# A change to a kernel

A Trainium2 kernel in raw Bass. Each change is traced through the code before it is run; then its result is given, and at the end why.

## The inputs

From the reference program:

~~~python
kernel_name = 'mk_conv_seq_d4_conv_nchw256_r4_bf6723'
~~~

The reference program's inputs, by name, type and shape:

~~~text
x: float32 [16, 64, 32, 32]
L0_conv_w_qkv: float32 [768, 64]
L0_conv_w_proj: float32 [64, 256]
L0_conv_b_proj: float32 [64]
L0_conv_g1: float32 [64]
L0_conv_beta1: float32 [64]
L0_conv_g2: float32 [64]
L0_conv_beta2: float32 [64]
L0_conv_w1: float32 [256, 64]
L0_conv_b1: float32 [256]
L0_conv_w2: float32 [64, 256]
L0_conv_b2: float32 [64]
L1_conv_w1: float32 [64, 64, 3, 3]
L1_conv_g1: float32 [64]
L1_conv_b1: float32 [64]
L1_conv_m1: float32 [64]
L1_conv_v1: float32 [64]
L1_conv_w2: float32 [64, 64, 3, 3]
L1_conv_g2: float32 [64]
L1_conv_b2: float32 [64]
L1_conv_m2: float32 [64]
L1_conv_v2: float32 [64]
L2_conv_weight: float32 [1, 64, 1, 1]
L2_conv_bias: float32 [1, 64, 1, 1]
L3_conv_ln_w: float32 [64]
L3_conv_ln_b: float32 [64]
L3_conv_W_in: float32 [256, 64]
L3_conv_conv_w: float32 [128, 4]
L3_conv_conv_b: float32 [128]
L3_conv_W_x: float32 [36, 128]
L3_conv_W_dt: float32 [128, 4]
L3_conv_b_dt: float32 [128]
L3_conv_A_log: float32 [128, 16]
L3_conv_Dp: float32 [128]
L3_conv_W_out: float32 [64, 128]
~~~

## The kernel

This version passes the check below. Parts that the changes do not touch are left out, as marked.

~~~python
from contextlib import ExitStack
import concourse.bass as bass
from concourse import mybir
ALU = mybir.AluOpType
ACT = mybir.ActivationFunctionType
F32 = mybir.dt.float32
BF16 = mybir.dt.bfloat16
AX_X = mybir.AxisListType.X
P = 128
NB, C, IMG = 16, 64, 32
S = IMG * IMG
HALF = S // 2
# ... lines 13 to 18 left out
GROUPS = HEADS // GH
SCALE = float(DH) ** -0.5
KB = S // P
# ... lines 22 to 24 left out
def layer_norm_phase(nc, sem, x_d, gain, shift, mean_m, out_d):
    with ExitStack() as ctx:
        sb = lambda name, shape, dt=F32: ctx.enter_context(nc.sbuf_tensor(name, shape, dt))
# ... lines 28 to 59 left out
        def _(pe):
            pe.wait_ge(consts_in, 3 * DMA)
            with pe.Fori(0, ROUNDS) as i:
                for u in range(FLIGHT):
                    pe.wait_ge(x_in[u // 2], 2 * (i + 1) * DMA)
                    pe.wait_ge(ln_done, FLIGHT * i + u + 1)
                    for h in range(2):
                        m = nc.tensor.matmul(stats[u][:, h * HALF:(h + 1) * HALF], mm[:], x[:, u, h * HALF:(h + 1) * HALF],
                                             start=True, stop=True)
                    m.then_inc(mean_done, 1)
                for u in range(FLIGHT):
                    pe.wait_ge(sq_done, FLIGHT * i + u + 1)
                    for h in range(2):
                        m = nc.tensor.matmul(stats[u][:, h * HALF:(h + 1) * HALF], mm[:], sq[:, u, h * HALF:(h + 1) * HALF],
# ... lines 74 to 76 left out
        def _(act):
# ... lines 78 to 80 left out
            with act.Fori(0, ROUNDS) as i:
# ... lines 82 to 84 left out
                for u in range(FLIGHT):
# ... lines 86 to 89 left out
                    nc.scalar.activation(rstd[:, u, :], rstd[:, u, :], ACT.Exp, scale=-0.5).then_inc(rstd_done, 1)
        @block.vector
        def _(dve):
            nc.vector.memset(eps[:], EPS).then_inc(eps_set, 1)
            dve.sem_inc(xc_done, FLIGHT)
            dve.sem_inc(xhat_done, FLIGHT)
            dve.wait_ge(consts_in, 3 * DMA)
            with dve.Fori(0, ROUNDS) as i:
                for u in range(FLIGHT):
                    dve.wait_ge(mean_done, FLIGHT * i + u + 1)
                    nc.vector.tensor_tensor(xc[:, u, :], x[:, u, :], stats[u][:], ALU.subtract).then_inc(xc_done, 1)
                for u in range(FLIGHT):
                    dve.wait_ge(rstd_done, FLIGHT * i + u + 1)
                    dve.wait_ge(xn_free, FLIGHT * i + u + 1)
                    nc.vector.tensor_tensor(xn[:, u, :], xc[:, u, :], rstd[:, u, :], ALU.mult).then_inc(xhat_done, 1)
                    dve.wait_ge(xhat_done, FLIGHT * i + u + 1 + FLIGHT)
                    nc.vector.tensor_scalar(xn[:, u, :], xn[:, u, :], gb[:, 0:1], gb[:, 1:2], ALU.mult, ALU.add).then_inc(xn_done, 1)
        @block.gpsimd
        def _(pool):
            pool.sem_inc(xn_free, FLIGHT)
            with pool.Fori(0, ROUNDS) as i:
                for u in range(FLIGHT):
                    pool.wait_ge(xn_done, FLIGHT * i + u + 1)
                    pool.dma_start(ov[bass.ds(FLIGHT * i + u, 1)].rearrange("a p s -> (a p) s"), xn[:, u, :])\
                        .then_inc(stored[u // 2], DMA)
                    if u % 2:
                        pool.wait_ge(stored[u // 2], 2 * (i + 1) * DMA)
                        pool.sem_inc(xn_free, 2)
def attention_phase(nc, sem, xn_d, wqkvT, ident_bf, attn_d):
    NG = NB * GROUPS
    STEPS = 2 * KB
    LATE = 5
    POOL_ADDS = (1, 2, 4, 6, 7)
    ONTO, ADDED, ADDED_BEFORE = 3, 5, 6
    SUMMED = len(POOL_ADDS)
# ... lines 125 to 133 stand in the diff
        ahead = kind in MADE_AHEAD or (kind == "turn" and which == 0) or (kind == "max" and s >= LATE)
        if stage == "lead":
            return ahead
        return not ahead if stage == "last" else True
    def period_units(stage):
        found, at = [], 0
        for s in range(STEPS):
            plan = [("max", h) for h in (0, 1)] + extra.get(s, []) + [("max", h) for h in (2, 3)]
            for kind, which in plan:
                if executed(stage, kind, which, s):
                    found.append((s, kind, which, at % SLOTS))
                at += 1
        return found
    UNITS = {stage: period_units(stage) for stage in ("lead", "first", "mid", "last")}
    N_MAX = {stage: sum(u[1] == "max" for u in us) for stage, us in UNITS.items()}
    N_EXTRA = {stage: len(us) - N_MAX[stage] for stage, us in UNITS.items()}
    def stage_before(stage, grp):
        if stage == "first":
            return "lead"
        return "first" if isinstance(grp, int) and grp == 1 else "mid"
    def counted_before(n, grp):
        if isinstance(grp, int) and grp <= 0:
            return n["lead"] * (grp + 1)
        return n["lead"] + n["first"] + n["mid"] * (grp - 1)
    def unit_count(stage, grp, unit):
        is_max = unit[1] == "max"
        same = [u for u in UNITS[stage] if (u[1] == "max") == is_max]
        return counted_before(N_MAX if is_max else N_EXTRA, grp) + same.index(unit) + 1
    def unit_of(stage, kind, which, s=None):
        return next(u for u in UNITS[stage] if u[1:3] == (kind, which) and s in (None, u[0]))
    def same_bank_before(stage, grp, unit):
        at = UNITS[stage].index(unit)
        for u in reversed(UNITS[stage][:at]):
            if u[3] == unit[3]:
                return stage, grp, u
        if stage == "lead":
            return None
        was = stage_before(stage, grp)
        return was, grp - 1, [u for u in UNITS[was] if u[3] == unit[3]][-1]
    with ExitStack() as ctx:
        sb = lambda name, shape, dt=F32: ctx.enter_context(nc.sbuf_tensor(name, shape, dt))
        ps = lambda name, shape: ctx.enter_context(nc.psum_tensor(name, shape, F32))
        xn = sb("at_xn", [P, S])
        w = sb("at_w", [P, 3 * INNER])
        ident = sb("at_ident", [P, P], BF16)
        ones = sb("at_ones", [P, P])
        ones_bf = sb("at_ones_bf", [P, P], BF16)
        QT = sb("at_QT", [P, 2, S])
        KT = sb("at_KT", [P, 2, S])
        QH = sb("at_QH", [P, 2, S], BF16)
        KH = sb("at_KH", [P, 2, S], BF16)
        V = sb("at_V", [P, 2, KB, P])
        probs = sb("at_probs", [P, KB, GH, HALF])
        prob_sums = sb("at_prob_sums", [P, 2, GH, HALF])
        pmax = sb("at_pmax", [P, KB, GH, 2])
# ... lines 189 to 195 stand in the diff
        O = ps("at_O", [P, HALF])
        names = ("consts_in", "consts_set", "xn_in", "max_ready", "max_done", "extra_ready", "extra_done", "cast_done",
                 "negm_done", "sc_ready", "exp_done", "pv_done", "pool_sums", "raw_done", "den_ready", "add_ready", "block_added", "lden_done",
                 "rden_done", "v_ready", "v_done", "od_free")
        (consts_in, consts_set, xn_in, max_ready, max_done, extra_ready, extra_done, cast_done, negm_done, sc_ready,
         exp_done, pv_done, pool_sums, raw_done, den_ready, add_ready, block_added, lden_done, rden_done,
         v_ready, v_done, od_free) = (sem(f"at_{n}") for n in names)
        att_stored = [sem(f"at_att_stored{n}") for n in range(2)]
        block = ctx.enter_context(nc.Block())
        def hs(h):
            return slice(h * HALF, (h + 1) * HALF)
        def blk(k):
            return slice(k * P, (k + 1) * P)
        def head(h):
            return slice(h * DH, (h + 1) * DH)
        CASTS = (("q", 0), ("k", 0), ("k", 1), ("q", 1))
        def casts(grp, kind, which):
            return 4 * (grp + 1) + CASTS.index((kind, which)) + 1
        def v_halves(grp, half):
            return 2 * (grp + 1) + half + 1
        def image_loop(eng, period):
            period(0, 0, "first")
            period(1, 1, "mid")
            with eng.Fori(0, 2) as i:
                for g in range((NB // 2 - 1) * GROUPS):
                    period((NB // 2 - 1) * GROUPS * i + GROUPS + g, g % GROUPS, "mid")
            period(NG - 2, 0, "mid")
            period(NG - 1, 1, "last")
        @block.sync
        def _(sp):
            for rows in (slice(0, C), slice(C, P)):
                sp.dma_start(w[rows, :], wqkvT).then_inc(consts_in, DMA)
            sp.dma_start(ident[:], ident_bf).then_inc(consts_in, DMA)
            def load_x(b):
                for rows in (slice(0, C), slice(C, P)):
                    sp.dma_start(xn[rows, :], xn_d[bass.ds(b, 1)].rearrange("a c s -> (a c) s")).then_inc(xn_in, DMA)
            def store(b, g, half):
                sp.wait_ge(od_free, 2 * (GROUPS * b + g) + half + 1)
                sp.dma_start(attn_d[bass.ds(b, 1), g * P:(g + 1) * P, hs(half)].rearrange("a c s -> (a c) s"),
                             att[:, half, :]).then_inc(att_stored[half], DMA)
            def image(b, stage):
                if stage != "first":
                    store(b - 1, 1, 1)
                if stage != "last":
                    at = "first" if stage == "first" else "mid"
                    sp.wait_ge(extra_ready, unit_count(at, GROUPS * b, unit_of(at, "q", 1)))
                    sp.wait_ge(v_ready, v_halves(GROUPS * b, 1))
                    load_x(b + 1)
                store(b, 0, 0)
                store(b, 0, 1)
                store(b, 1, 0)
            load_x(0)
            image(0, "first")
            with sp.Fori(0, 2) as i:
                for n in range(NB // 2 - 1):
                    image((NB // 2 - 1) * i + 1 + n, "mid")
            image(NB - 1, "last")
            store(NB - 1, 1, 1)
            for half in range(2):
                sp.wait_ge(att_stored[half], NG * DMA)
        @block.tensor
        def _(pe):
            pe.wait_ge(consts_in, 3 * DMA)
            pe.wait_ge(consts_set, 3)
            def wait_for_bank(stage, grp, unit):
                before = same_bank_before(stage, grp, unit)
                if before:
                    pe.wait_ge(max_done if before[2][1] == "max" else extra_done, unit_count(*before))
            def maxima(stage, grp, par, s, heads):
                later, quad = max_quad(s)
                if not executed(stage, "max", heads[0], s):
                    return
                p = par if later == 0 else 1 - par
                for kind, which, at in (("k", 0, 0), ("k", 1, 1), ("q", 1, KB)):
                    if quad == at and heads[0] == 0:
                        pe.wait_ge(cast_done, casts(grp + later - 1, kind, which))
                for h in heads:
                    unit = unit_of(stage, "max", h, s)
                    wait_for_bank(stage, grp, unit)
                    nc.tensor.matmul(ring[:, unit[3], :], QH[head(h), p, blk(quad // 2)], KH[head(h), p, hs(quad % 2)],
                                     start=True, stop=True).then_inc(max_ready, 1)
            def project(stage, grp, par, kind, half):
                if not executed(stage, kind, half, 0):
                    return
                if (kind, half) == ("q", 0) and par == 1:
                    pe.wait_ge(xn_in, (grp + 3) * DMA)
                unit = unit_of(stage, kind, half)
                wait_for_bank(stage, grp, unit)
                n = "qk".index(kind)
                rows = slice(n * C, (n + 1) * C)
                at = n * INNER + (1 - par) * P
                nc.tensor.matmul(ring[:, unit[3], :], w[rows, at:at + P], xn[rows, hs(half)],
                                 start=True, stop=True).then_inc(extra_ready, 1)
            def values_projected(stage, grp, par, half):
                if stage == "last":
                    return
                if stage == "lead" or (stage == "first" and half == 0):
# ... lines 293 to 299 stand in the diff
                    k = half * KB // 2 + n
                    m = nc.tensor.matmul(O[:, blk(n)], xn[rows, blk(k)], w[rows, at:at + P], start=True, stop=True)
                m.then_inc(v_ready, 1)
            def turn(stage, grp, half):
                if not executed(stage, "turn", half, 0):
                    return
                unit = unit_of(stage, "turn", half)
                wait_for_bank(stage, grp, unit)
                pe.wait_ge(negm_done, 2 * (grp + 1 - half) + half + 1)
                for k in range(KB // 2):
                    m = nc.tensor.matmul(ring[:, unit[3], blk(k)], negm[:, half * KB // 2 + k, :, :].rearrange("p h d -> p (h d)"),
                                         ident[:], start=True, stop=True)
                m.then_inc(extra_ready, 1)
            def denominator(src, start, stop):
# ... lines 314 to 321 stand in the diff
                pe.wait_ge(pool_sums, SUMMED * (of_half + 1))
                denominator(prob_sums[:, half, :, :], False, True).then_inc(den_ready, 1)
            def scores(stage, grp, par, s):
                half, kb = divmod(s, KB)
                for h in range(GH):
                    if h % 2 == 0 and not (stage == "first" and s == 0):
                        pe.wait_ge(exp_done, 2 * (STEPS * grp + s - 1) + h // 2 + 1)
                    nc.tensor.matmul(sc[:, h, :], KT[head(h), par, blk(kb)], QT[head(h), par, hs(half)], start=True, stop=False)
                    if kb == 0 and h == 1:
                        at = stage if half else stage_before(stage, grp)
                        pe.wait_ge(extra_done, unit_count(at, grp if half else grp - 1, unit_of(at, "turn", half)))
                    if h % 2:
                        for of in (h - 1, h):
                            row = slice(of * DH, of * DH + 1)
                            m = nc.tensor.matmul(sc[:, of, :], ones_bf[row, :], nrow[row, half, :], start=False, stop=True)
# ... lines 337 to 346 stand in the diff
                    m = nc.tensor.matmul(O[head(h), :], V[:, par, kb, head(h)], probs[:, kb, h, :],
                                         start=(kb == 0), stop=(kb == KB - 1))
                m.then_inc(pv_done, 1)
            def half_before(grp, par, half):
                return (grp, par, 0) if half else (grp - 1, 1 - par, 1)
            def period(grp, par, stage):
                for s in range(STEPS):
                    half, kb = divmod(s, KB)
                    closes = stage != "lead" and not (stage == "first" and half == 0)
                    was_grp, was_par, was_half = half_before(grp, par, half)
# ... lines 357 to 368 stand in the diff
                                values(stage, grp, par, half, k)
                            elif closes:
                                values(stage, was_grp, was_par, was_half, k)
# ... lines 372 to 383 stand in the diff
            image_loop(pe, period)
        @block.scalar
        def _(act):
# ... lines 387 to 392 stand in the diff
                if not (isinstance(grp, int) and grp == 0):
                    act.wait_ge(att_stored[half], grp * DMA)
                nc.scalar.activation(att[:, half, :], O[:], ACT.Copy).then_inc(raw_done, 1)
            def reciprocal(of_half):
                act.wait_ge(den_ready, of_half + 1)
                first = isinstance(of_half, int) and of_half == 0
                if not first:
# ... lines 400 to 408 stand in the diff
                                     ACT.Copy).then_inc(v_done, 1)
            def period(grp, par, stage):
                for s in range(STEPS):
                    half, kb = divmod(s, KB)
                    closes = stage != "lead" and not (stage == "first" and half == 0)
                    if stage != "lead":
                        if not (stage == "first" and half == 0):
                            act.wait_ge(pv_done, STEPS * grp + s - KB + 1)
                            if kb == 0 or kb in POOL_ADDS:
                                act.wait_ge(pool_sums, SUMMED * (2 * grp + half - 1) + POOL_ADDS.index(max(kb, 1)) + 1)
                            if kb == ONTO:
                                act.wait_ge(lden_done, 2 * grp + half)
                            if kb == ADDED:
                                act.wait_ge(block_added, DMA * (2 * grp + half))
                        for pair in range(2):
                            act.wait_ge(sc_ready, 2 * (STEPS * grp + s) + pair + 1)
                            two = slice(2 * pair, 2 * pair + 2)
                            nc.scalar.activation(probs[:, kb, two, :].rearrange("p h q -> p (h q)"),
                                                 sc[:, two, :].rearrange("p h q -> p (h q)"), ACT.Exp,
# ... lines 428 to 437 stand in the diff
                        unit = unit_of(stage, kind, which)
                        if kind == "turn":
                            take(stage, grp, unit, nrow[:, which, :])
                        else:
                            take(stage, grp, unit, {"q": QT, "k": KT}[kind][:, 1 - par, hs(which)])
                if stage == "last":
                    take_raw(grp, 1)
                    reciprocal(2 * NG - 1)
            period(-1, 1, "lead")
            image_loop(act, period)
        @block.vector
        def _(dve):
            nc.vector.memset(ones[:], 1.0).then_inc(consts_set, 1)
            nc.vector.memset(ones_bf[:], 1.0).then_inc(consts_set, 1)
            nc.vector.memset(negm[:], 0.0).then_inc(consts_set, 1)
            dve.wait_ge(consts_set, 3)
            def reduce(stage, grp, s, heads):
                if not executed(stage, "max", heads[0], s):
                    return
                _, quad = max_quad(s)
                for h in heads:
                    unit = unit_of(stage, "max", h, s)
                    dve.wait_ge(max_ready, unit_count(stage, grp, unit))
                    nc.vector.tensor_reduce(pmax[:, quad // 2, h, quad % 2:quad % 2 + 1], ring[:, unit[3], :], AX_X, ALU.max,
                                            negate=True).then_inc(max_done, 1)
            def combine(stage, grp, s, half):
                if not executed(stage, "turn", half, s):
                    return
                dve.wait_ge(max_done, unit_count(stage, grp, unit_of(stage, "max", 3, s)))
                four = slice(half * KB // 2, (half + 1) * KB // 2)
                nc.vector.tensor_reduce(negm[:, four, :, 0], pmax[:, four, :, :], AX_X, ALU.min).then_inc(negm_done, 1)
# ... lines 469 to 492 stand in the diff
                        combine(stage, grp, s, 0)
                if stage == "last":
                    normalise(grp, 1)
            period(-1, 1, "lead")
            image_loop(dve, period)
        @block.gpsimd
        def _(pool):
            def period(grp, par, stage):
                for half in range(2):
                    for n, k in enumerate(POOL_ADDS):
                        if k == ADDED_BEFORE:
                            pool.wait_ge(exp_done, 2 * (STEPS * grp + KB * half + ADDED) + 2)
                            pool.wait_ge(pv_done, STEPS * grp + KB * half + ONTO + 1)
                            if not (isinstance(grp, int) and grp == 0 and half == 0):
                                pool.wait_ge(block_added, DMA * (2 * grp + half))
                            pool.sem_inc(add_ready, 1)
                            pool.dma_start(probs[:, ONTO, :, :], probs[:, ADDED, :, :], accum_op=ALU.add).then_inc(block_added, DMA)
                        pool.wait_ge(exp_done, 2 * (STEPS * grp + KB * half + k) + 2)
                        if n:
                            pool.wait_ge(pool_sums, SUMMED * (2 * grp + half) + n)
                        before = probs[:, 0, :, :] if n == 0 else prob_sums[:, half, :, :]
                        nc.gpsimd.tensor_tensor(prob_sums[:, half, :, :], before, probs[:, k, :, :], ALU.add).then_inc(pool_sums, 1)
            image_loop(pool, period)
def feed_forward_conv_phase(nc, sem, attn_d, x_d, wpT, b_proj, g2, beta2, w1T, b1, w2T, b2, mean_m,
                            c1, bn1, c2, bn2, out_d, total):
    ROUNDS = PAIRS // 2
    FF = w1T.shape[1]
    M = FF // P
    PADDED = IMG + 2
    KH = 3
    with ExitStack() as ctx:
        sb = lambda name, shape, dt=F32: ctx.enter_context(nc.sbuf_tensor(name, shape, dt))
# ... lines 525 to 528 left out
        cw = sb("fc_cw", [P, 2, 2 * KH, C])
# ... lines 530 to 534 left out
        att = sb("fc_att", [P, 2, 2, GROUPS, S])
# ... lines 536 to 565 left out
        def hs(h):
            return slice(h * HALF, (h + 1) * HALF)
        def first(t, u, b):
# ... lines 569 to 584 left out
        def _(sp):
            sp.dma_start(wp[:], wpT.rearrange("(g p) c -> p g c", p=P)).then_inc(first_in, DMA)
            sp.dma_start(mm[:], mean_m).then_inc(first_in, DMA)
            def load(i, u):
                sp.wait_ge(y_done, 2 * i + u + 1)
                sp.wait_ge(proj_done, 2 * i + u + 1)
                for b in range(2):
                    for g in range(GROUPS):
                        sp.dma_start(att[:, u, b, g, :], av[bass.ds(2 * i + u, 1), b, g].rearrange("a q s -> (a q) s"))\
# ... lines 594 to 599 left out
            for n, c in enumerate((c1, c2)):
                taps = c.rearrange("i (y x) o -> i y x o", y=KH)
                for x_tap, to in enumerate((cw[0:C, n, 0:KH, :], cw[C:P, n, 0:KH, :], cw[0:C, n, KH:, :])):
                    sp.dma_start(to, taps[:, :, x_tap, :]).then_inc(consts_in, DMA)
# ... lines 604 to 608 left out
        def _(pe):
            pe.sem_inc(proj_done, 2)
            pe.wait_ge(first_in, 2 * DMA)
            def statistics(dst, src, u, done):
                for h in range(2):
                    m = nc.tensor.matmul(dst[u][:, hs(h)], mm[:], src[:, u, hs(h)], start=True, stop=True)
                m.then_inc(done, 1)
            def conv(dst, src, n, u, h):
                for t in range(2 * KH):
                    y0, x0 = h * IMG // 2 + t % KH, 2 * (t // KH)
                    for b in range(2):
                        m = nc.tensor.matmul(dst[u][rows(b), hs(h)], cw[:, n, t, :],
                                             src[:, u, b, y0:y0 + IMG // 2, x0:x0 + IMG],
                                             start=(t == 0), stop=(t == 2 * KH - 1))
                return m
            def project(i, u):
                pe.wait_ge(in_sem[u], (i + 1) * (2 * GROUPS + 1) * DMA)
                pe.wait_ge(c1_done, 4 * i + 2 * u + 2)
                for h in range(2):
                    for g in range(GROUPS):
                        for b in range(2):
                            m = nc.tensor.matmul(A[u][rows(b), hs(h)], wp[:, g, :], att[:, u, b, g, hs(h)],
                                                 start=(g == 0), stop=(g == GROUPS - 1))
                m.then_inc(proj_done, 1)
# ... lines 633 to 638 left out
            def hidden(i, u):
                pe.wait_ge(yn_done, 2 * i + u + 1)
                for t in range(2 * M):
# ... lines 642 to 644 left out
                    for h in range(2):
                        m = nc.tensor.matmul(dst[u][:, hs(h)], w1[:, t // M, (t % M) * P:(t % M + 1) * P], yn[:, u, hs(h)],
                                             start=True, stop=True)
                    m.then_inc(ff1_done, 1)
            def second_layer(i, u):
                pe.wait_ge(relu_done, (2 * i + u + 1) * 2 * M)
                for h in range(2):
                    for m in range(M):
                        for b in range(2):
                            k = nc.tensor.matmul(B[u][rows(b), hs(h)], w2[:, m, :], hid[:, u, b, m, hs(h)],
                                                 start=(m == 0), stop=(m == M - 1))
                k.then_inc(ff2_done, 1)
            def a_pass(back, front):
                i, u = back
                if front:
                    project(*front)
# ... lines 661 to 675 left out
            for stage in (project, means, variances):
# ... lines 677 to 683 left out
        def _(act):
# ... lines 685 to 687 left out
            for n in range(2):
                nc.scalar.activation(bn[:, 4 * n:4 * n + 1], cols[:, 4 * n + 7:4 * n + 8], ACT.Ln, bias=eps[:]).then_inc(bn_ln, 1)
                act.wait_ge(bn_ln, n + 1)
                nc.scalar.activation(bn[:, 4 * n + 1:4 * n + 2], bn[:, 4 * n:4 * n + 1], ACT.Exp, scale=-0.5).then_inc(bn_inv, 1)
# ... lines 692 to 696 left out
            def deviations_and_hidden(i, u):
# ... lines 698 to 700 left out
                nc.scalar.activation(rstd[:, u, :], rstd[:, u, :], ACT.Exp, scale=-0.5).then_inc(rstd_done, 1)
# ... lines 702 to 705 left out
            def pad(i, u):
                act.wait_ge(y2_done, 2 * i + u + 1)
                for b in range(2):
                    m = nc.scalar.activation(first(pad1, u, b), img(y2[rows(b), u, :]), ACT.Copy)
                m.then_inc(pad1_first, 1)
            def relu_conv1(i, u, h):
                act.wait_ge(conv1_done, 4 * i + 2 * u + h + 1)
                for b in range(2):
                    m = nc.scalar.activation(first(pad2, u, b)[:, lines(h), :], img(A[u][rows(b), :])[:, lines(h), :],
                                             ACT.Relu, bias=bn[rows(b), 2:3], scale=bn[rows(b), 1:2])
# ... lines 716 to 735 left out
        def _(dve):
# ... lines 737 to 740 left out
            for n in range(2):
                nc.vector.memset(cw[C:P, n, KH:, :], 0.0).then_inc(cleared, 1)
            nc.vector.memset(total[:], 0.0).then_inc(total_done, 2)
            for n in range(2):
                dve.wait_ge(bn_inv, n + 1)
                k = 4 * n
                nc.vector.tensor_tensor(bn[:, k + 1:k + 2], bn[:, k + 1:k + 2], cols[:, k + 4:k + 5], ALU.mult).then_inc(bn_tmp, 1)
                dve.wait_ge(bn_tmp, 2 * n + 1)
                nc.vector.tensor_tensor(bn[:, k + 3:k + 4], bn[:, k + 1:k + 2], cols[:, k + 6:k + 7], ALU.mult).then_inc(bn_tmp, 1)
# ... lines 750 to 760 left out
            def scale(i, u):
                dve.wait_ge(rstd_done, 2 * i + u + 1)
                nc.vector.tensor_tensor(yn[:, u, :], yc[:, u, :], rstd[:, u, :], ALU.mult).then_inc(xhat_done, 1)
                dve.wait_ge(xhat_done, 2 * i + u + 1)
                nc.vector.tensor_scalar(yn[:, u, :], yn[:, u, :], cols[:, 1:2], cols[:, 2:3], ALU.mult, ALU.add)\
# ... lines 766 to 774 left out
            def copy_conv1(i, u, h):
                dve.wait_ge(c1_done, 4 * i + 2 * u + h + 5)
                for b in range(2):
                    m = nc.vector.tensor_copy(second(pad2, u, b)[:, lines(h), :], first(pad2, u, b)[:, lines(h), :])
                m.then_inc(pad2_second, 1)
            def a_pass(back, front):
# ... lines 781 to 787 left out
                if front:
                    scale(*front)
                dve.wait_ge(conv2_done, 2 * i + u + 1)
                nc.vector.scalar_tensor_tensor(out=res[:, u, :], in0=B[u][:], scalar=bn[:, 5:6],
                                               in1=y2[:, u, :], op0=ALU.mult, op1=ALU.add).then_inc(res_done, 1)
# ... lines 793 to 797 left out
            for stage in (add_x, centre, scale, add_y):
# ... lines 799 to 815 left out
def whitening_phase(nc, sem, x_d, total, pair_m, mask_m, ident_m, centred, wm):
    NC, ITERATIONS = 16, 5
    ROUNDS = PAIRS // 2
    with ExitStack() as ctx:
        sb = lambda name, shape, dt=F32: ctx.enter_context(nc.sbuf_tensor(name, shape, dt))
# ... lines 821 to 884 left out
        def _(act):
# ... lines 886 to 899 left out
            nc.scalar.activation(col[:, 3:4], col[:, 2:3], ACT.Exp, scale=0.5).then_inc(act_step, 1)
        @block.vector
        def _(dve):
            nc.vector.memset(gram[:], 0.0).then_inc(gram_done, 2)
            dve.wait_ge(mean_sum, 1)
            nc.vector.tensor_scalar(mean[:], small[:, 0:1], 1.0 / (NB * S), None, ALU.mult).then_inc(mean_done, 1)
# ... lines 906 to 918 left out
            nc.vector.tensor_tensor(gram[:], gram[:], mask[:], ALU.mult).then_inc(dve_step, 1)
# ... lines 920 to 922 left out
            nc.vector.scalar_tensor_tensor(out=sigma[:], in0=small[:], scalar=1.0 / (NB * S), in1=mask[:],
                                           op0=ALU.mult, op1=ALU.mult).then_inc(dve_step, 1)
            dve.wait_ge(dve_step, 3)
            nc.vector.scalar_tensor_tensor(out=sigma[:], in0=ident[:], scalar=EPS, in1=sigma[:],
                                           op0=ALU.mult, op1=ALU.add).then_inc(dve_step, 1)
            dve.wait_ge(dve_step, 4)
            nc.vector.tensor_tensor(diag[:], sigma[:], ident[:], ALU.mult).then_inc(dve_step, 1)
# ... lines 930 to 934 left out
            nc.vector.tensor_scalar(sn[:], sigma[:], col[:, 1:2], None, ALU.mult).then_inc(dve_step, 1)
            nc.vector.tensor_copy(pw[0][:], ident[:]).then_inc(dve_step, 1)
            for n in range(ITERATIONS):
# ... lines 938 to 941 left out
                nc.vector.tensor_scalar(half_q[:], small[:], 0.5, None, ALU.mult).then_inc(dve_step, 1)
                dve.wait_ge(dve_step, 12 + 4 * n)
                nc.vector.scalar_tensor_tensor(out=pw[0][:], in0=pw[0][:], scalar=1.5, in1=half_q[:],
                                               op0=ALU.mult, op1=ALU.subtract).then_inc(dve_step, 1)
            dve.wait_ge(dve_step, 9 + 4 * ITERATIONS)
            dve.wait_ge(act_step, 2)
            nc.vector.tensor_scalar(wm[:], pw[0][:], col[:, 3:4], None, ALU.mult).then_inc(dve_step, 1)
            dve.wait_ge(dve_step, 10 + 4 * ITERATIONS)
def whiten_norm_phase(nc, sem, x, wm, weight, bias, ln_w, ln_b, mean_m, xw_d, xn_d):
    ROUNDS = PAIRS // FLIGHT
    with ExitStack() as ctx:
        sb = lambda name, shape, dt=F32: ctx.enter_context(nc.sbuf_tensor(name, shape, dt))
# ... lines 954 to 961 left out
        bank = [ctx.enter_context(nc.psum_tensor(f"wn_bank{u}", [P, S], F32)) for u in range(FLIGHT)]
# ... lines 963 to 979 left out
        def _(pe):
            pe.wait_ge(consts_in, 5 * DMA)
            with pe.Fori(0, ROUNDS) as i:
                for n, (src, done) in enumerate(((x, white_done), (xw, mean_done), (sq, var_done))):
                    for u in range(FLIGHT):
# ... lines 985 to 991 left out
                        for h in range(2):
                            hs = slice(h * HALF, (h + 1) * HALF)
                            m = nc.tensor.matmul(bank[u][:, hs], (wm if n == 0 else mm)[:], moving[:, hs], start=True, stop=True)
                        m.then_inc(done, 1)
        @block.scalar
        def _(act):
# ... lines 998 to 1000 left out
            with act.Fori(0, ROUNDS) as i:
# ... lines 1002 to 1004 left out
                for u in range(FLIGHT):
# ... lines 1006 to 1008 left out
                    nc.scalar.activation(rstd[:, u, :], rstd[:, u, :], ACT.Exp, scale=-0.5).then_inc(rstd_done, 1)
        @block.vector
        def _(dve):
            nc.vector.memset(eps[:], EPS).then_inc(eps_set, 1)
            dve.wait_ge(consts_in, 5 * DMA)
            with dve.Fori(0, ROUNDS) as i:
                for u in range(FLIGHT):
                    dve.wait_ge(white_done, FLIGHT * i + u + 1)
                    dve.wait_ge(free, FLIGHT * i + u + 1)
                    nc.vector.tensor_scalar(xw[:, u, :], bank[u][:], cols[:, 0:1], cols[:, 1:2], ALU.mult, ALU.add)\
# ... lines 1019 to 1022 left out
                for u in range(FLIGHT):
                    dve.wait_ge(rstd_done, FLIGHT * i + u + 1)
                    nc.vector.tensor_tensor(xn[:, u, :], xc[:, u, :], rstd[:, u, :], ALU.mult).then_inc(xhat_done, 1)
                    dve.wait_ge(xhat_done, FLIGHT * i + u + 1)
                    nc.vector.tensor_scalar(xn[:, u, :], xn[:, u, :], cols[:, 2:3], cols[:, 3:4], ALU.mult, ALU.add)\
# ... lines 1028 to 1040 left out
def state_space_phase(nc, sem, xn_d, xw_d, w_inT, conv_w, conv_b, w_xT, w_dtT, b_dt, a_log, d_p, w_outT,
# ... lines 1042 to 1050 left out
    with ExitStack() as ctx:
        sb = lambda name, shape, dt=F32: ctx.enter_context(nc.sbuf_tensor(name, shape, dt))
        ps = lambda name: ctx.enter_context(nc.psum_tensor(name, [P, S], F32))
# ... lines 1054 to 1097 left out
        def hs(h):
            return slice(h * HALF, (h + 1) * HALF)
        TURN = 3
# ... lines 1101 to 1170 left out
        def _(pe):
# ... lines 1172 to 1180 left out
            def unit(b, par, k):
                if k == 0:
# ... lines 1183 to 1186 left out
                    for h in range(2):
                        for k in range(KC // 2):
                            m = nc.tensor.matmul(aux[:, hs(h)], w_taps[:, k, :], xn[:, h * HALF + 2 * k:(h + 1) * HALF + 2 * k],
                                                 start=(k == 0), stop=(k == KC // 2 - 1))
                elif k == 1:
                    pe.wait_ge(pre_done, b + 1)
                    for h in range(2):
                        m = nc.tensor.matmul(aux[:, hs(h)], w_in[0:C, DI:2 * DI], xn[0:C, KC - 1 + h * HALF:KC - 1 + (h + 1) * HALF],
                                             start=True, stop=True)
                elif k == 2:
                    pe.wait_ge(gate_done, b + 1)
                    pe.wait_ge(u_done, b + 1)
                    for h in range(2):
                        m = nc.tensor.matmul(aux[0:2 * N + R, hs(h)], w_x[:], u_in[:, par, hs(h)], start=True, stop=True)
                else:
# ... lines 1202 to 1204 left out
                    for h in range(2):
                        m = nc.tensor.matmul(aux[:, hs(h)], w_dt[rows, :], dt[rows, hs(h)], start=True, stop=True)
                m.then_inc(aux_ready, 1)
            pe.sem_inc(y_ready, DEPTH)
            def spread(dst, first, b, par, n):
                for h in range(2):
                    m = nc.tensor.matmul(dst[:, hs(h)], select[:, first + n, :], bc[0:3 * 2 * N, par, hs(h)],
                                         start=True, stop=True)
                return m
            def add_state(b, par, n):
                pe.wait_ge(seen_done, b * N + n + 2)
                if n == 0:
                    pe.wait_ge(y_step, b + 1)
                    for h in range(2):
                        nc.tensor.matmul(Y[:, hs(h)], diag[:, KC, :], u_in[:, par, hs(h)], start=True, stop=False)
                for h in range(2):
                    m = nc.tensor.matmul(Y[:, hs(h)], ident[:], seen[:, n % DEPTH, hs(h)], start=False, stop=(n == N - 1))
                m.then_inc(y_ready, 1)
            def step(b, par, n):
# ... lines 1224 to 1227 left out
                for at, k in ((AT_X, 0), (AT_Z, 1), (AT_BC, 2), (AT_DT, 3)):
                    if n == at:
                        unit(b + 1, 1 - par, k)
            for k in range(4):
                unit(0, 0, k)
# ... lines 1233 to 1236 left out
            with pe.Fori(0, NB // 2) as j:
                for g in range(2):
                    b = 2 * j + g
                    before = (b, g, TURN - 1)
                    for now in loop_steps(b, g):
                        step(*now)
                        add_state(*before)
                        before = now
                        if now[2] == 1:
# ... lines 1246 to 1248 left out
                            for h in range(2):
                                nc.tensor.matmul(aux[0:C, hs(h)], w_out[:], yv[:, hs(h)], start=True, stop=False)
                                m = nc.tensor.matmul(aux[0:C, hs(h)], ident[0:C, 0:C], xw[:, g, hs(h)], start=False, stop=True)
                            m.then_inc(out_ready, 1)
        @block.scalar
        def _(act):
# ... lines 1255 to 1275 left out
            def softplus(b):
# ... lines 1277 to 1282 left out
                nc.scalar.activation(soft[0][:], soft[0][:], ACT.Exp, scale=-1.0).then_inc(exp_done, 1)
# ... lines 1284 to 1295 left out
            nc.scalar.activation(a_neg[:], a_neg[:], ACT.Exp).then_inc(a_exp, 1)
# ... lines 1297 to 1306 left out
            def make_decay(b, par, n):
                if n == 0:
                    act.wait_ge(delta_done, b + 1)
                for h in range(2):
# ... lines 1311 to 1315 left out
                    nc.scalar.activation(decay[:, hs(h)], delta[:, par, hs(h)], ACT.Exp, scale=a_neg[:, n:n + 1])\
# ... lines 1317 to 1341 left out
        def _(dve):
# ... lines 1343 to 1348 left out
            for k in range(KC + 1):
                nc.vector.tensor_scalar(diag[:, k, :], ident[:], cw[:, k:k + 1] if k < KC else cols[:, 2:3], None, ALU.mult)\
# ... lines 1351 to 1355 left out
            nc.vector.tensor_scalar(a_neg[:], a_neg[:], -1.0, None, ALU.mult).then_inc(a_set, 1)
            take_rest(0, 0)
            def scan(b, par, n):
# ... lines 1359 to 1361 left out
                nc.vector.tensor_tensor_scan(now[:, hs(0)], decay[:, hs(0)], drive[:, n % DEPTH, hs(0)], 0.0,
                                             ALU.mult, ALU.add).then_inc(first_half_done, 1)
                dve.wait_ge(first_half_done, b * N + n + 1)
                dve.wait_ge(decay_done, 2 * (b * N + n) + 2)
                nc.vector.tensor_tensor_scan(now[:, hs(1)], decay[:, hs(1)], drive[:, n % DEPTH, hs(1)], now[:, HALF - 1:HALF],
                                             ALU.mult, ALU.add).then_inc(state_done, 1)
            def see(b, par, n):
# ... lines 1369 to 1371 left out
                nc.vector.tensor_tensor(seen[:, n % DEPTH, :], state[:, n % 2, :], Cp[:], ALU.mult).then_inc(seen_done, 1)
            def finish(b, par, n):
                if n == 0:
                    dve.wait_ge(y_ready, (b + 1) * N + DEPTH)
                    nc.vector.tensor_tensor(yv[:], gate[:, par, :], Y[:], ALU.mult).then_inc(y_step, 1)
# ... lines 1377 to 1393 left out
        def _(pool):
            pool.sem_inc(drive_done, DEPTH)
            def make_drive(b, par, n):
# ... lines 1397 to 1400 left out
                nc.gpsimd.tensor_tensor(drive[:, n % DEPTH, :], du[:, par, :], bsb[:, n % SLOTS, :], ALU.mult).then_inc(drive_done, 1)
# ... lines 1402 to 1405 left out
            def make_du(b, par):
# ... lines 1407 to 1411 left out
                nc.gpsimd.tensor_tensor(du[:, par, :], delta[:, par, :], u_in[:, par, :], ALU.mult).then_inc(du_done, 1)
# ... lines 1413 to 1430 left out
def conv_transformer_ssm(nc, a, out):
    with ExitStack() as ctx:
        def sem(name):
            return ctx.enter_context(nc.semaphore(name))
        def scratch(name, shape):
            return nc.dram_tensor(name, shape, F32, kind="Internal").ap()
# ... lines 1437 to 1458 left out
def kernel(**inputs):
# ... lines 1460 to 1480 left out
    for name, v in arrays.items():
        v = np.ascontiguousarray(v)
        sent[f"in_{name}"] = v
        args[name] = nc.dram_tensor(f"in_{name}", v.shape, mybir.dt.from_np(v.dtype), kind="ExternalInput").ap()
    out = nc.dram_tensor("out", (NB, C, IMG, IMG), F32, kind="ExternalOutput").ap()
# ... lines 1486 to 1488 left out
~~~

## The check

Each version is built for the chip and then run in the instruction-level simulator with its race detector on. The run must end, and the outputs must be finite and agree with the reference within bounds. A version can fail by a data race, a semaphore race, a deadlock, NaN or inf, wrong values, a read of memory that it has not written, or a refusal by the build. The simulator fills memory that was never written with NaN and refuses most reads of bytes that still belong to an earlier tile.

## Change 1, to the kernel above

~~~diff
--- before.py
+++ after.py
@@ -125,9 +125,9 @@
     SLOTS = 3
     extra = {0: [("q", 0)], 1: [("k", 0)], 3: [("k", 1)], 7: [("turn", 1)], 9: [("q", 1)], 15: [("turn", 0)]}
     MADE_AHEAD = ("q", "k")
-    ADDED_AT, SUMS_AT, V_AT = 2, 2, 3
+    V_AT, SUMS_AT = 1, 2
     LAST_KB = KB - 1
-    PV_AT = {0: (LAST_KB,), 4: (0, 1), 5: (2, 3), 6: (4, 5), 7: (6,)}
+    PV_AT = {0: (LAST_KB,), 3: (0,), 4: (1, 2), 5: (3, 4), 6: (5,), 7: (6,)}
     def max_quad(s):
         return (0, STEPS - LATE + s) if s < LATE else (1, s - LATE)
     def executed(stage, kind, which, s):
@@ -189,7 +189,6 @@
         negm = sb("at_negm", [P, KB, GH, DH], BF16)
         nrow = sb("at_nrow", [P, 2, HALF], BF16)
         lden = sb("at_lden", [P, HALF])
-        rden = sb("at_rden", [P, HALF])
         att = sb("at_att", [P, 2, HALF])
         sc = ps("at_sc", [P, GH, HALF])
         ring = ps("at_ring", [P, SLOTS, HALF])
@@ -293,7 +292,7 @@
                     if v_halves(grp, half) > 1:
                         pe.wait_ge(v_done, v_halves(grp, half) - 1)
                 else:
-                    pe.wait_ge(lden_done, 2 * grp + half)
+                    pe.wait_ge(raw_done, 2 * grp + half)
                 at = 2 * INNER + (1 - par) * P
                 rows = slice(half * C, (half + 1) * C)
                 for n in range(KB // 2):
@@ -314,8 +313,11 @@
                 for h in range(GH):
                     m = nc.tensor.matmul(O[head(h), :], ones[:, head(h)], src[:, h, :], start=start, stop=stop)
                 return m
-            def denominators_added(of_half):
-                pe.wait_ge(raw_done, of_half + 1)
+            def denominators_added(of_half, v_count):
+                if v_count is None:
+                    pe.wait_ge(raw_done, of_half + 1)
+                else:
+                    pe.wait_ge(v_done, v_count)
                 pe.wait_ge(block_added, DMA * (of_half + 1))
                 denominator(probs[:, ONTO, :, :], True, False)
             def denominators_sums(of_half, half):
@@ -337,10 +339,10 @@
                         m.then_inc(sc_ready, 1)
             def values(stage, grp, par, half, kb):
                 if kb == 0:
-                    if stage == "last":
-                        pe.wait_ge(lden_done, 2 * grp + half)
+                    if stage == "first" and half == 0:
+                        pe.wait_ge(v_done, v_halves(grp, half))
                     else:
-                        pe.wait_ge(v_done, v_halves(grp, half))
+                        pe.wait_ge(od_free, 2 * grp + half)
                 if kb == KB - 1:
                     pe.wait_ge(exp_done, 2 * (STEPS * grp + KB * half + kb) + 2)
                 for h in range(GH):
@@ -357,12 +359,14 @@
                     if stage != "lead":
                         scores(stage, grp, par, s)
                     maxima(stage, grp, par, s, (0, 1))
-                    if closes and kb == ADDED_AT:
-                        denominators_added(2 * grp + half - 1)
-                    if closes and kb == SUMS_AT:
-                        denominators_sums(2 * grp + half - 1, was_half)
                     if kb == V_AT:
                         values_projected(stage, grp, par, half)
+                    if closes and kb == SUMS_AT:
+                        denominators_added(2 * grp + half - 1, None if stage == "last" else v_halves(grp, half))
+                        denominators_sums(2 * grp + half - 1, was_half)
+                    for kind, which in extra.get(s, []):
+                        if kind != "turn":
+                            project(stage, grp, par, kind, which)
                     if stage != "lead":
                         for k in PV_AT.get(kb, ()):
                             if kb:
@@ -372,12 +376,10 @@
                     for kind, which in extra.get(s, []):
                         if kind == "turn":
                             turn(stage, grp, which)
-                        else:
-                            project(stage, grp, par, kind, which)
                     maxima(stage, grp, par, s, (2, 3))
                 if stage == "last":
                     values(stage, grp, par, 1, KB - 1)
-                    denominators_added(2 * NG - 1)
+                    denominators_added(2 * NG - 1, None)
                     denominators_sums(2 * NG - 1, 1)
             pe.wait_ge(xn_in, 2 * DMA)
             period(-1, 1, "lead")
@@ -387,6 +389,8 @@
             nc.scalar.preload_act_table_set("natural_log_exp_and_others")
             def take(stage, grp, unit, to):
                 act.wait_ge(extra_ready, unit_count(stage, grp, unit))
+                if unit[1] in MADE_AHEAD:
+                    act.wait_ge(cast_done, casts(grp, *unit[1:3]))
                 nc.scalar.activation(to, ring[:, unit[3], :], ACT.Copy).then_inc(extra_done, 1)
             def take_raw(grp, half):
                 act.wait_ge(pv_done, STEPS * grp + KB * (half + 1))
@@ -400,9 +404,7 @@
                     act.wait_ge(rden_done, of_half)
                 nc.scalar.activation(lden[:], O[:], ACT.Ln).then_inc(lden_done, 1)
                 act.wait_ge(lden_done, of_half + 1)
-                if not first:
-                    act.wait_ge(od_free, of_half)
-                nc.scalar.activation(rden[:], lden[:], ACT.Exp, scale=-1.0).then_inc(rden_done, 1)
+                nc.scalar.activation(O[:], lden[:], ACT.Exp, scale=-1.0).then_inc(rden_done, 1)
             def take_v(grp, par, half):
                 act.wait_ge(v_ready, v_halves(grp, half))
                 nc.scalar.activation(V[:, 1 - par, half * KB // 2:(half + 1) * KB // 2, :].rearrange("p k d -> p (k d)"), O[:],
@@ -428,10 +430,10 @@
                                                  scale=SCALE).then_inc(exp_done, 1)
                     if closes and kb == 0:
                         take_raw(grp if half else grp - 1, 1 - half)
+                    if stage != "last" and kb == V_AT:
+                        take_v(grp, par, half)
                     if closes and kb == SUMS_AT:
                         reciprocal(2 * grp + half - 1)
-                    if stage != "last" and kb == V_AT:
-                        take_v(grp, par, half)
                     for kind, which in extra.get(s, []):
                         if not executed(stage, kind, which, s):
                             continue
@@ -469,24 +471,25 @@
             def cast(stage, grp, par, kind, which):
                 if not executed(stage, kind, which, which):
                     return
-                of, to = {"q": (QT, QH), "k": (KT, KH)}[kind]
-                dve.wait_ge(extra_done, unit_count(stage, grp, unit_of(stage, kind, which)))
-                nc.vector.tensor_copy(to[:, 1 - par, hs(which)], of[:, 1 - par, hs(which)]).then_inc(cast_done, 1)
+                to = {"q": QH, "k": KH}[kind]
+                unit = unit_of(stage, kind, which)
+                dve.wait_ge(extra_ready, unit_count(stage, grp, unit))
+                nc.vector.tensor_copy(to[:, 1 - par, hs(which)], ring[:, unit[3], :]).then_inc(cast_done, 1)
             def normalise(grp, half):
                 dve.wait_ge(raw_done, 2 * grp + half + 1)
                 dve.wait_ge(rden_done, 2 * grp + half + 1)
-                nc.vector.tensor_tensor(att[:, half, :], att[:, half, :], rden[:], ALU.mult).then_inc(od_free, 1)
+                nc.vector.tensor_tensor(att[:, half, :], att[:, half, :], O[:], ALU.mult).then_inc(od_free, 1)
             def period(grp, par, stage):
                 for s in range(STEPS):
+                    if s == SUMS_AT + 1 and stage not in ("lead", "first"):
+                        normalise(grp - 1, 1)
+                    if s == KB + SUMS_AT + 1 and stage != "lead":
+                        normalise(grp, 0)
                     reduce(stage, grp, s, (0, 1))
-                    if s == 3 and stage not in ("lead", "first"):
-                        normalise(grp - 1, 1)
-                    if s == KB + 3 and stage != "lead":
-                        normalise(grp, 0)
-                    reduce(stage, grp, s, (2, 3))
                     for kind, which in extra.get(s, []):
                         if kind in MADE_AHEAD:
                             cast(stage, grp, par, kind, which)
+                    reduce(stage, grp, s, (2, 3))
                     if s == LATE - 1:
                         combine(stage, grp, s, 1)
                     if s == LATE + KB - 1:
~~~

### Trace

1. The diff, in order.
- Constants: `V_AT` 3→1, `SUMS_AT` stays 2, `ADDED_AT` goes; `PV_AT` becomes 3:(0), 4:(1,2), 5:(3,4), 6:(5), 7:(6), 0:(7).
- The SBUF buffer `rden` goes.
- `values_projected`: `lden_done` wait becomes `raw_done`.
- `denominators_added`: waits `v_done`, or `raw_done` when `v_count` is None.
- `values` at kb 0: waits `od_free`, or `v_done` for first/half 0.
- PE period: V projection, then denominators, then q/k projections, then PV.
- `take` waits `cast_done` for q/k.
- `reciprocal` writes Exp into PSUM `O`; its `od_free` wait goes.
- ACT: `take_v` precedes `reciprocal`.
- DVE: `cast` reads `ring` after `extra_ready`; `normalise` reads `O` and opens s=3 and s=11; `cast` precedes `reduce (2,3)`.

2. Coverage of `PV_AT`: 0 | 1,2 | 3,4 | 5 | 6 | 7, each once and in order, so start at kb 0 and stop at kb 7 remain right. Are the probabilities ready? `scores` at step s waits, at h=2, for `exp_done` of 2*(STEPS*grp+s-1)+2, so blocks up to s-1 are written. The tightest uses are block 4 at step 5, 5 at step 6, 6 at step 7; block 7 has its own wait. All covered.

3. `O` is [128, 512] fp32, one 2 KiB bank, so its phases must be strictly serial. Middle trip, grp=2, half=0, of_half=3:
- s=0: PV block 7 brings `pv_done` to 32; ACT `take_raw` waits 32, copies `O`, `raw_done`=4.
- s=1: PE waits `raw_done`>=2*2+0=4, projects V into `O`; ACT waits `v_ready`>=7, copies out, `v_done`=7.
- s=2: PE waits `v_done`>=v_halves(2,0)=7, writes denominators, `den_ready`=4; ACT waits 4, Ln reads `O`, `lden_done`=4, waits it, Exp writes `O`, `rden_done`=4.
- s=3: DVE `normalise(1,1)` waits `rden_done`>=4, reads `O`, `od_free`=4; PE `values` kb 0 waits `od_free`>=4.
Every engine hand-over has a wait. The PSUM collision rule in the Trainium skill, that two engines on one bank and quadrant collide, is met by this chain.

4. First trips. Lead: half 0 has v_halves 1 and no wait; half 1 waits `v_done`>=1. First, half 0: projection waits `v_done`>=2, `values` waits `v_done`>=3, so `take_v` has emptied `O`. First, half 1: projection waits `raw_done`>=1, denominators `v_done`>=4, `values` `od_free`>=1, supplied by `normalise(0,0)` at s=11. The numbers meet.

5. Last: grp=31. No projection, so `v_count` is None and denominators wait `raw_done`>=of_half+1, with `take_raw` at kb 0 supplying it. `values` waits `od_free`>=62 and 63, from `normalise(30,1)` and `normalise(31,0)`. The tail uses `raw_done`>=64. All reachable.

6. Does `values` still know V was written, now that its `v_done` wait went? V[:, par] of grp was filled in grp-1, final count v_halves(grp-1,1). PE waited for exactly that in grp-1 half 1 `denominators_added`; for grp 0, `v_done`>=3 exceeds 2. As for overwriting, `take_v` writes V[:, 1-par] at s=1, after `v_ready`, which follows the s=0 PV block 7 that last read that buffer. Closed.

7. Legality of the new operands: ACT writing fp32 to PSUM is allowed. `normalise` has one PSUM tensor input and one SBUF. `cast` reads fp32 PSUM and writes bf16 SBUF. `lden` is rewritten only after `act.wait_ge(rden_done, of_half)`, which the context keeps; `first` is still used there.

8. `cast` and `take` both read one `ring` slot. Can they collide or be overrun? `take` waits `casts(grp, kind, which)`; for q1 in lead that is 4*0+3+1=4, and DVE's cast order q0,k0,k1,q1 at s=0,1,3,9 matches. So ACT reads after DVE, and `extra_done` follows both; `wait_for_bank` uses it. Safe.

9. `cast_done` used to imply that QT/KT were written, and no longer does. Who guards `KT`/`QT` in `scores` for h=0? For s>0 or later groups, `exp_done` at the previous step comes from ACT after its takes; ACT is strict FIFO per the Trainium skill. For first, s=0 has no such wait. But in lead, q1 at s=9 takes one of three slots; maxima at s=9 and 10 refill that slot, and `wait_for_bank` then waits `extra_done` for q1's count, which comes after q0, k0, k1. PE has therefore seen all four writes before `scores(first, s=0)`. The lost implication is replaced by the bank wait.

10. WAR on QH/KH: `cast` at grp s=0 writes index 1-par, last read by maxima at grp-1 s<5. DVE's own `reduce` waited `max_ready` for those. Ordered.

11. Cycle search. DVE blocks at s=3 on `rden_done`, which needs ACT s=2, which needs PE denominators at s=2, which need `take_v` (ACT s=1), `block_added` and all `pool_sums` of the half before. ACT at s=1 then waits for cast k0 on DVE s=1, fed by PE s=1 after projection of V. PE reaches s=2 denominators needing only DVE reductions of s<=2, which precede the block. PE at s=3 issues k1's projection before PV 0, and DVE's `normalise` does not depend on either. At s=9, PE order V then q1 equals ACT order `take_v` then `take`. No cycle.

12. The q0 projection now sits before PV block 7 and, for par 1, waits `xn_in`. The load waits `extra_ready` q1 and `v_ready` of grp 2b (both s=9) and, before that in SP order, `od_free`>=4b, produced at grp 2b s=3. None needs PV 7 of that group's half 1. No hang. Reading xn by V at s=1 follows that q0 wait at s=0.

13. Pool DMA: needs `pv_done` for block 3 (PE step 5) and exp of block 5; both come without the DMA. Next half's exp of block 3 waits `lden_done`, given at s=2 after the denominators read it. Exp of block 5 waits `block_added`. Intact.

14. Arithmetic: the reciprocal in `O` is the same fp32 Exp, and bf16 casts see the same projection values, so results should not move. No fault survives. The riskiest access is ACT's Exp into `O` read by DVE and then overwritten by PE; `rden_done` and `od_free>=2*grp+half` close it. A pass is forecast.

Verdict before the run: it passes the check (chance of passing: 88 in 100).

### Result

The version passed the check. It also gave the right result on a Trainium2 chip.

## Why change 1 passed

A near version failed with a data race:

~~~text
PsumBankConflict: PSUM bank conflict (core 0): Activation READ(at_ring) and the earlier DVE READ(at_ring) both use PSUM bank 6, partitions 0-31, and nothing orders them: the earlier instruction is DVE instruction #29 and engine Activation is only synchronized with DVE instructions through #28.
Prior Instruction I-17621 : DVE TensorCopy wait:S[at_extra_ready]>=1 out=[dt.bfloat16@at_QH_set:[[2048, 128], [1, 512]]] in=[dt.float32@at_ring_set+1024:[[1536, 128], [1, 512]]]  update:S[at_cast_done]++1
[cut]
~~~

From that version to this one:

~~~diff
--- before.py
+++ after.py
@@ -261,6 +261,4 @@
                 if before:
                     pe.wait_ge(max_done if before[2][1] == "max" else extra_done, unit_count(*before))
-                    if before[2][1] in "qk":
-                        pe.wait_ge(cast_done, casts(before[1], *before[2][1:3]))
             def maxima(stage, grp, par, s, heads):
                 later, quad = max_quad(s)
@@ -392,4 +390,6 @@
             def take(stage, grp, unit, to):
                 act.wait_ge(extra_ready, unit_count(stage, grp, unit))
+                if unit[1] in MADE_AHEAD:
+                    act.wait_ge(cast_done, casts(grp, *unit[1:3]))
                 nc.scalar.activation(to, ring[:, unit[3], :], ACT.Copy).then_inc(extra_done, 1)
             def take_raw(grp, half):
~~~

The easiest place to break is the `ring` slot of a q or k projection. `cast` used to read `QT`/`KT` after `extra_done`; now it reads `ring[:, unit[3], :]` on the same `extra_ready` that starts ACT's `take`. The line that keeps this right is `act.wait_ge(cast_done, casts(grp, *unit[1:3]))` in `take`: ACT reads only after DVE's copy. `extra_done` then follows both readers, so `wait_for_bank` needs only that count.

The near version had the new `cast_done` wait only in PE's `wait_for_bank`. That guarded the next write, not the two readers. Its message names DVE TensorCopy #29, into `at_QH`, waiting `at_extra_ready` >= 1, and an Activation read of `at_ring`, "only synchronized with DVE instructions through #28". Offset +1024 is slot 2, where q half 0 falls in the lead (third unit of s=0).

The rule, in the message and in the Trainium skill's PSUM page, is that two engines may not use one bank and quadrant at once, reads against reads included.

The other new sharing, bank `O`, is serial by count: `pv_done`, `raw_done`, `v_ready`, `v_done`, `den_ready`, `lden_done`, `rden_done`, and `od_free` before `values` at kb 0.

The trace in hindsight. The forecast was right. Step 8 decided it: it asked whether `cast` and `take` collide on one slot and closed it with the `cast_done` wait, casts(-1, "q", 1) = 4 recounting correctly. The near run shows the suspicion was real.

Step 9 has a false detail: "maxima at s=9 and 10 refill that slot". In the lead q half 1 is unit 42, slot 0; heads 2 and 3 at s=9 take slots 1 and 2, and the first refill is head 0 at s=10, unit 45. That maximum still waits for q1's `extra_done`, so the conclusion stands.

Step 11 says that PE reaches the denominators at s=2 "needing only DVE reductions of s<=2". In a middle period, head 0 at s=2 (unit 10, slot 1) also waits for `extra_done` of k half 0 (unit 7), and so for DVE's cast at s=1. That cast precedes `normalise` at s=3 too, so there is still no cycle.

The counts in steps 3, 4, 5, 6 and 12 recount correctly. The passing run settles the open doubts about a cycle and about the exponential written into `O`.

To carry over. When a change lets a second engine read a PSUM bank directly, on the same semaphore that releases the first reader, check for a wait between the two readers as well as one before the bank's next write.
